# A change to a kernel

A Trainium2 kernel in Tile. Each change is traced through the code before it is run; then its result is given, and at the end why.

## The inputs

The reference program's inputs, by name, type and shape:

~~~text
x: float32 [32, 64, 256]
ctx_2048: float32 [32, 64, 256]
mask_BxS2_bk0: bool [32, 64]
L0_attn_Wq: float32 [256, 256]
L0_attn_bq: float32 [256]
L0_attn_Wk: float32 [256, 64]
L0_attn_bk: float32 [64]
L0_attn_Wv: float32 [256, 64]
L0_attn_bv: float32 [64]
L0_attn_Wo: float32 [256, 256]
L0_attn_bo: float32 [256]
L0_attn_alpha: float32 [16]
L0_xattn_gamma: float32 []
L0_ffn_Wr: float32 [8, 256]
L0_ffn_Wg: float32 [8, 176, 256]
L0_ffn_Wu: float32 [8, 176, 256]
L0_ffn_Wd: float32 [8, 256, 176]
L0_ffn_Wsg: float32 [352, 256]
L0_ffn_Wsu: float32 [352, 256]
L0_ffn_Wsd: float32 [256, 352]
L1_attn_W_in: float32 [1288, 256]
L1_attn_conv_w: float32 [768, 4]
L1_attn_conv_b: float32 [768]
L1_attn_dt_bias: float32 [8]
L1_attn_A_log: float32 [8]
L1_attn_D: float32 [8]
L1_attn_norm_weight: float32 [512]
L1_attn_W_out: float32 [256, 512]
L1_xattn_norm_w: float32 [256]
L1_xattn_wq: float32 [256, 256]
L1_xattn_wk: float32 [256, 256]
L1_xattn_wv: float32 [256, 256]
L1_xattn_wo: float32 [256, 256]
L1_xattn_wg: float32 [256, 256]
L1_ffn_gate_w: float32 [8, 256]
L1_ffn_w1: float32 [704, 256]
L1_ffn_w3: float32 [704, 256]
L1_ffn_w2: float32 [256, 704]
L1_ffn_a1: float32 [8, 16, 256]
L1_ffn_b1: float32 [8, 704, 16]
L1_ffn_a3: float32 [8, 16, 256]
L1_ffn_b3: float32 [8, 704, 16]
L1_ffn_a2: float32 [8, 16, 704]
L1_ffn_b2: float32 [8, 256, 16]
~~~

## The kernel

This version passes the check below. Parts that the changes do not touch are left out, as marked.

~~~python
import math
from contextlib import ExitStack
import numpy as np
import concourse.bass as bass
import concourse.tile as tile
from concourse import mybir
from concourse._compat import with_exitstack
F32 = mybir.dt.float32
F32R = mybir.dt.float32r
U8 = mybir.dt.uint8
I32 = mybir.dt.int32
AF = mybir.ActivationFunctionType
ALU = mybir.AluOpType
AX = mybir.AxisListType
PSUM = bass.MemoryType.PSUM
DRAM = bass.MemoryType.DRAM
MUL, ADD, SUB, MAX, MIN = ALU.mult, ALU.add, ALU.subtract, ALU.max, ALU.min
P = 128
B, S, D = 32, 64, 256
NT = B * S // P
NB = 4
TPB = NT // NB
BT = TPB * P
NEG = -1.0e30
LN_EPS = 1e-5
E0, F0, FS0 = 8, 176, 352
EF = E0 * F0
FT = EF + FS0
NFC = (FT + P - 1) // P
F1 = 704
NF1 = (F1 + P - 1) // P
_OFF, C_W = {}, 0
for _n, _w in (
    ("cos", 16), ("sin", 8), ("nsin", 8), ("caus", 64), ("hm", 8), ("gm", 4), ("ones2", 32),
    ("tri", 64), ("after", P), ("id", P), ("lt", 64), ("selA", P), ("selB", P),
    ("mA", 1), ("mB", 1), ("jm", 4), ("two", P), ("ahead", 64), ("selb", P),
):
    _OFF[_n] = (C_W, C_W + _w)
    C_W += _w
def _bc(ap, axis, n):
    ap = ap.unsqueeze(axis)
    shape = list(ap.shape)
    shape[axis] = n
    return ap.to_broadcast(shape)
def _interleave(programs, width, lag=1):
    waiting, running, since = list(programs), [], lag
    while waiting or running:
        if waiting and len(running) < width and (since >= lag or not running):
            ready, g = waiting[0] if isinstance(waiting[0], tuple) else (None, waiting[0])
            if ready is None or ready():
                waiting.pop(0)
                running.append(g)
                since = 0
            else:
                assert running
        for g in list(running):
            if next(g, "end") == "end":
                running.remove(g)
        since += 1
def _after(ready, program):
    while not ready():
        yield
    yield from program
UPTO = 6
B1, W1, L1 = 2, 10, 3
L4, L5, W5 = 2, 2, 11
I5 = 9
A3, R3 = 4, 3
W2, L2, G2 = 4, 8, (4, 4)
@with_exitstack
def decoder_kernel(ctx: ExitStack, tc: tile.TileContext, a, out):
    nc = tc.nc
    mm = nc.tensor.matmul
    tt = nc.vector.tensor_tensor
    gtt = nc.gpsimd.tensor_tensor
    const = ctx.enter_context(tc.tile_pool(name="const", bufs=1))
    res = ctx.enter_context(tc.tile_pool(name="res", bufs=1))
    sm = ctx.enter_context(tc.tile_pool(name="sm", bufs=3))
    dram = ctx.enter_context(tc.tile_pool(name="dram", bufs=1, space=DRAM))
    banks = {}
    def use_psum(phase, name, **bufs):
        banks.clear()
        for tag, n in bufs.items():
            banks[tag] = phase.enter_context(
                tc.tile_pool(name=f"{name}{tag}", bufs=n, space=PSUM)
            )
    def ps1(name, tag="s"):
        return banks[tag].tile([P, 512], F32, tag=tag, name=name)
    def ps2(name, tag="d"):
        return banks[tag].tile([P, 2, 512], F32, tag=tag, name=name)
    def split(hi, lo, src, hi_engine=nc.gpsimd, lo_engine=nc.gpsimd):
        if hi_engine is nc.scalar:
            nc.scalar.copy(hi, src)
        else:
            hi_engine.tensor_copy(hi, src)
        lo_engine.tensor_tensor(lo, src, hi, SUB)
    def fetch(parts, src, stage, lo_engine=nc.gpsimd, scale=None):
        shape = list(src.shape)
        s = stage[0:shape[0], 0:int(np.prod(shape[1:]))]
        if len(shape) == 3:
            s = s.rearrange("p (k n) -> p k n", k=shape[1])
        nc.sync.dma_start(out=s, in_=src)
        if scale is not None:
            scale(s)
        split(*parts, s, nc.scalar, lo_engine)
    def mm3(o, terms, start=True, stop=True, again=False):
        n = len(terms)
        for k, ((lh, ll), (rh, rl)) in enumerate(terms):
            for f, (x, y) in enumerate(((ll, rh), (lh, rl), (lh, rh))):
                mm(
                    o, lhsT=x, rhs=y, start=start and k == 0 and f == 0,
                    stop=stop and k == n - 1 and f == 2, skip_group_check=again,
                )
    def use_table(name):
        tc.keep_in_program_order(nc.scalar.preload_act_table_set(name))
    def use_exp():
        use_table("natural_log_exp_and_others")
    def use_silu():
        use_table("silu_and_others")
    def rsqrt_of(dst, src, eps, scale=1.0):
        nc.scalar.activation(dst, src, AF.Ln, bias=eps, scale=scale)
        nc.scalar.activation(dst, dst, AF.Exp, scale=-0.5)
    use_exp()
    cst = const.tile([P, C_W], F32, name="cst")
    nc.sync.dma_start(out=cst, in_=a["consts"])
    K = {n: cst[:, lo:hi] for n, (lo, hi) in _OFF.items()}
    ident, hmask, tri = K["id"], K["hm"], K["tri"]
    def exact(pool, n):
        t = pool.tile([P, P], F32R, name=n + "r")
        nc.scalar.copy(t, K[n])
        return t
    def spread(name, w, pool):
        n = a[w].shape[0]
        t = pool.tile([P, n], F32, name=name)
        nc.sync.dma_start(out=t, in_=a[w].partition_broadcast(P))
        return t
    eps_ln = const.tile([P, 1], F32, name="eps_ln")
    nc.vector.memset(eps_ln, LN_EPS)
    eps_rms = const.tile([P, 1], F32, name="eps_rms")
    nc.vector.memset(eps_rms, 1e-6)
    ngamma = spread("gamma", "L0_gamma", const)
    nc.vector.tensor_scalar(ngamma, ngamma, -1.0, None, MUL)
    xt = [res.tile([P, D], F32, name=f"x{i}") for i in range(NT)]
    xTh = [res.tile([P, 2, BT], F32R, name=f"xTh{i}") for i in range(NB)]
    xTl = [res.tile([P, 2, BT], F32R, name=f"xTl{i}") for i in range(NB)]
    def xT_of(blk, k, s=slice(None)):
        return xTh[blk][:, k, s], xTl[blk][:, k, s]
    def halves(w, *idx):
        return w[0][idx], w[1][idx]
    def ln_stats(t, mv):
        st = sm.tile([P, 6], F32, name="ln_st")
        nc.vector.bn_stats(st, t)
        nc.vector.bn_aggr(mv, st)
    def ln_apply(i, t, mean, rstd):
        nc.vector.tensor_scalar(xt[i], t, mean, rstd, SUB, MUL)
    def transpose_x(i):
        blk, j = divmod(i, TPB)
        pt = ps1("pt_x")
        for k in range(2):
            nc.tensor.transpose(pt[:, k * P:(k + 1) * P], xt[i][:, k * P:(k + 1) * P], ident)
        yield
        v = pt[:, 0:2 * P].rearrange("p (k t) -> p k t", k=2)
        h = xTh[blk][:, :, j * P:(j + 1) * P]
        nc.scalar.copy(h, v)
        yield
        tt(xTl[blk][:, :, j * P:(j + 1) * P], v, h, SUB)
    def layernorm(i, t, transposed=True):
        mv = sm.tile([P, 2], F32, name="ln_mv")
        ln_stats(t, mv)
        yield
        rs = sm.tile([P, 1], F32, name="ln_rs")
        rsqrt_of(rs, mv[:, 1:2], eps_ln)
        yield
        ln_apply(i, t, mv[:, 0:1], rs)
        if transposed:
            yield
            yield from transpose_x(i)
    def rsqrt_newton(dst, v, n):
        half = sm.tile([P, n], I32, name="rq_half")
        nc.vector.tensor_scalar(half, v.bitcast(I32), 1, None, ALU.arith_shift_right)
        nc.vector.tensor_scalar(dst.bitcast(I32), half, -1.0, float(0x5F3759DF), MUL, ADD)
        u = sm.tile([P, n], F32, name="rq_u")
        for _ in range(3):
            nc.vector.scalar_tensor_tensor(u, dst, -0.5, dst, MUL, MUL)
            tt(u, u, v, MUL)
            nc.vector.scalar_tensor_tensor(dst, u, 1.5, dst, ADD, MUL)
    def layernorm_block(blk, ts, transposed=True):
        mv = sm.tile([P, TPB, 2], F32, name="ln_mv4")
# ... lines 189 to 191 left out
        rs = sm.tile([P, TPB], F32, name="ln_rs4")
        v = sm.tile([P, TPB], F32, name="ln_v4")
        nc.vector.tensor_scalar(v, mv[:, :, 1], LN_EPS, None, ADD)
        rsqrt_newton(rs, v, TPB)
        for j in range(TPB):
            ln_apply(blk * TPB + j, ts[j], mv[:, j, 0:1], rs[:, j:j + 1])
            yield
            if transposed:
                yield from transpose_x(blk * TPB + j)
    def ranks(pool, scratch, sc, n):
        gt, eq = scratch.rearrange("p (a n e j) -> a p n e j", a=2, e=8, j=8)
        of_j = _bc(sc, 2, 8)
        of_e = _bc(sc, 3, 8)
        tt(gt, of_j, of_e, ALU.is_gt)
        tt(eq, of_j, of_e, ALU.is_equal)
        tt(eq, eq, _bc(K["lt"].rearrange("p (e j) -> p e j", e=8), 1, n), MUL)
        tt(gt, gt, eq, ADD)
        rk = pool.tile([P, n, 8], F32, name="rk")
        nc.vector.tensor_reduce(rk, gt, AX.X, ADD)
        return rk
    def router_logits(pool, stage, blk, wr):
# ... lines 213 to 220 left out
        lg = pool.tile([P, TPB, 8], F32, name="lg")
# ... lines 222 to 224 left out
    def dump():
        for i in range(NT):
            nc.sync.dma_start(out=out[i * P:(i + 1) * P, :], in_=xt[i])
    NR = 3
    layer0 = ctx.enter_context(ExitStack())
    w2p = layer0.enter_context(tc.tile_pool(name="w2p", bufs=1))
    cps, cms, xss = [], [], []
    def init2():
        for n in range(NR):
            cps.append(w2p.tile([P, 4, 4, D], F32R, name=f"cp{n}"))
            cms.append(w2p.tile([P, 2, 4, 4, 32], F32, name=f"cm{n}"))
            xss.append(w2p.tile([P, 4, D], F32R, name=f"xs{n}"))
# ... lines 237 to 256 left out
    dcs = [dram.tile([P, 8, 3, D], F32, name=f"dc{n}") for n in range(2)]
    def stack_context(pool, n, dq):
        parts = [pool.tile([P, D], F32R, name=f"c{k}", bufs=1) for k in "hl"]
        fetch(
            parts,
            a["ctx"][n * 1024:(n + 1) * 1024, :]
            .rearrange("(p d) q -> p d q", d=8)[:, dq, :],
            pool.tile([P, D], F32, name="cn", bufs=1),
        )
        for c, v in enumerate((parts[0], parts[0], parts[1])):
            nc.sync.dma_start(out=dcs[n][:, dq, c, :], in_=v.bitcast(F32))
    def ctx2(i):
# ... lines 269 to 276 left out
        cT = w2p.tile([P, 2, P], F32, name="cT")
# ... lines 278 to 286 left out
    with ExitStack() as phase:
        w0p = phase.enter_context(tc.tile_pool(name="w0p", bufs=1))
        use_psum(phase, "p1", s=8)
        wk = phase.enter_context(tc.tile_pool(name="p1", bufs=B1))
        st = phase.enter_context(tc.tile_pool(name="st1", bufs=2))
        def stage():
            return st.tile([P, 512], F32, name="stg")
        def load_split(name, src, n, lo_engine):
            h = w0p.tile([P, 2, n], F32R, name=name + "h")
            lo = w0p.tile([P, 2, n], F32R, name=name + "l")
            for k in range(2):
                fetch((h[:, k], lo[:, k]), src[:, k, :], stage(), lo_engine)
            return h, lo
        def load_xT(blk, at, n, lo_engine):
            f = slice(at, at + n)
            parts = xTh[blk][:, :, f], xTl[blk][:, :, f]
            fetch(
                parts,
                a["xT"].rearrange("(k p) t -> p k t", p=P)[:, :, blk * BT + at:blk * BT + at + n],
                stage(), lo_engine,
            )
        def load_x(i):
            nc.sync.dma_start(out=xt[i], in_=a["x"][i * P:(i + 1) * P, :])
        wqkv = load_split("wqkv", a["L0_qkv"].rearrange("(k p) n -> p k n", p=P), 384, nc.vector)
        load_xT(0, 0, P, nc.vector)
        bias = w0p.tile([P, 640], F32R, name="bias")
# ... lines 313 to 321 left out
        caus = w0p.tile([P, 8, S], F32R, name="caus")
# ... lines 323 to 326 left out
        NV = 2 * (17 // L1 + 2)
        vbd = []
        for n in range(NV):
            t = w0p.tile([P, 2, 32], F32, name=f"vbd{n}")
            nc.gpsimd.memset(t, 0.0)
            vbd.append(t)
        def prepare():
            for i in range(2, TPB):
                load_x(i)
            yield
            for blk in range(1, NB):
                for at in range(0, BT, 2 * P):
                    load_xT(blk, at, 2 * P, nc.vector)
                for i in range(blk * TPB, (blk + 1) * TPB):
                    load_x(i)
# ... lines 342 to 353 left out
        def tile1(i):
# ... lines 355 to 371 left out
            sq = wk.tile([P, 20, 16], F32, name="sq", tag="scr")
            nc.scalar.activation(sq.rearrange("p h d -> p (h d)"), pq[:, 0:320], AF.Square)
            yield
            rn = sm.tile([P, 20], F32, name="rn")
# ... lines 376 to 384 left out
            qk = wk.tile([P, 20, 16], F32, name="qk")
            tt(qk, pq[:, 0:320].rearrange("p (h d) -> p h d", d=16), _bc(rn, 2, 16), MUL)
            yield
            ro = wk.tile([P, 20, 16], F32, name="ro")
            tt(ro, qk, _bc(K["cos"], 1, 20), MUL)
            cr = wk.tile([P, 20, 8, 2], F32, name="cr", tag="scr")
# ... lines 391 to 396 left out
            qx = wk.tile([P, 4, 2, 4, 16], F32R, name="qx")
            kx = wk.tile([P, 2, 2, 64], F32R, name="kx")
# ... lines 399 to 418 left out
            kT = wk.tile([P, 2 * P], F32, name="kT")
            nc.scalar.copy(kT, ptk[:, 0:2 * P])
            qT = wk.tile([P, 2, 4, S], F32R, name="qT")
# ... lines 422 to 426 left out
            kbd = wk.tile([P, 2, 2, 4, S], F32R, name="kbd")
# ... lines 428 to 434 left out
            for b in range(2):
                psc = ps1("psc")
                mm(psc, lhsT=idr, rhs=caus.rearrange("p h s -> p (h s)"), start=True, stop=False)
                for p in range(2):
                    for v in range(2):
                        mm(
                            psc[:, p * 256:(p + 1) * 256],
                            lhsT=qT[:, b, 2 * p:2 * p + 2, :].rearrange("p i q -> p (i q)"),
                            rhs=kbd[:, v, b].rearrange("p g s -> p (g s)"),
                            start=False, stop=v == 1 and p == 1,
                        )
                sc.append(psc.rearrange("p (h s) -> p h s", s=S))
            yield
            pr = wk.tile([P, 2, 8, S], F32, name="pr")
            mx = sm.tile([P, 2, 8], F32, name="mx")
# ... lines 450 to 456 left out
            for b in range(2):
                ppt.append(ps1("ppt"))
                for c in range(4):
                    nc.tensor.transpose(
# ... lines 461 to 465 left out
            prT = wk.tile([P, 2, 4, P], F32, name="prT")
# ... lines 467 to 482 left out
            R = wk.tile([P, 256], F32, name="R")
# ... lines 484 to 486 left out
            yf = wk.tile([P, 2, 2, S], F32, name="yf")
# ... lines 488 to 494 left out
            yh = wk.tile([P, 2, P], F32R, name="yh")
            yl = wk.tile([P, 2, P], F32R, name="yl")
# ... lines 497 to 506 left out
            t = wk.tile([P, D], F32, name="t")
            tt(t, po[:, 0:D], xt[i], ADD)
            yield from layernorm(i, t, transposed=False)
        _interleave([tile1(0), prepare()] + [tile1(i) for i in range(1, NT)], W1 + 1, L1)
    if UPTO == 1:
        return dump()
# ... lines 513 to 515 left out
    def size3(c):
        return min(P, FT - c * P)
    def both(pool, name, *shape):
        return [pool.tile([P, *shape], F32R, name=name + n) for n in "hl"]
    def load3(c, pool, stage):
        m = size3(c)
        f = slice(c * P, c * P + m)
        gu, wd = both(pool, f"gu{c}", 2, 2, m), both(pool, f"wd{c}", D)
        w3[c] = gu, wd
        for n, w in enumerate(("L0_g", "L0_u")):
            src = a[w].rearrange("(k p) n -> p k n", p=P)[:, :, f]
            fetch(halves(gu, slice(None), n), src, stage(), nc.vector)
            yield
        fetch(halves(wd, slice(0, m)), a["L0_d"][f, :], stage())
        yield
    def start3():
        w3e = layer3.enter_context(tc.tile_pool(name="w3e", bufs=1, side="right"))
        def stage():
            return w3e.tile([P, D], F32, name="stg3e", bufs=2)
        wr = both(w3e, "wr3", 2, 8)
        oh = w3e.tile([P, EF], F32R, name="oh")
        wT = [w3e.tile([P, BT], F32R, name=f"wT{blk}") for blk in range(NB)]
        wx = [w3e.tile([P, TPB, 64], F32R, name=f"wx{n}") for n in range(2)]
        e3.update(wr=wr, oh=oh, wT=wT, wx=wx, pool=w3e)
        for t in [oh] + wT + wx:
            nc.gpsimd.memset(t.bitcast(F32), 0.0)
            yield
        fetch(wr, a["L0_r"].rearrange("(k p) n -> p k n", p=P), stage())
        yield
        for n in range(0, EF, D):
            f = slice(n, min(n + D, EF))
            s = stage()[0:8, 0:f.stop - n]
            nc.sync.dma_start(out=s, in_=a["onehot"][:, f])
            for r in (0, 32):
                nc.scalar.copy(oh[r:r + 8, f], s)
            yield
        for c in range(EARLY3):
            yield from load3(c, w3e, stage)
    def scratch3():
        return e3["pool"].tile([P, BT], F32, name="scr3")
    def router3(wk, scratch, blk):
        lg = yield from router_logits(wk, scratch, blk, e3["wr"])
        mx = wk.tile([P, TPB], F32, name="rt_mx")
        nc.vector.tensor_reduce(mx, lg, AX.X, MAX)
        ex = wk.tile([P, TPB, 8], F32, name="rt_ex")
        tt(ex, lg, _bc(mx, 2, 8), SUB)
        yield
        nc.scalar.activation(ex, ex, AF.Exp)
        yield
        den = wk.tile([P, TPB], F32, name="rt_den")
        nc.vector.tensor_reduce(den, ex, AX.X, ADD)
        nc.vector.reciprocal(den, den)
        tt(ex, ex, _bc(den, 2, 8), MUL)
        rk = ranks(wk, scratch(), ex, TPB)
        sel = wk.tile([P, TPB, 8], F32, name="rt_sel")
        nc.vector.tensor_scalar(sel, rk, 1.5, None, ALU.is_lt)
        tt(ex, ex, sel, MUL)
        w = e3["wx"][blk % 2]
        split(w[:, :, 0:8], w[:, :, 32:40], ex)
        yield
        pw = ps1("pwT")
        for j in range(TPB):
            nc.tensor.transpose(pw[0:64, j * P:(j + 1) * P], w[:, j].bitcast(F32), ident)
        nc.scalar.copy(e3["wT"][blk][0:64], pw[0:64])
        yield
    with ExitStack() as phase:
        use_psum(phase, "p2", d=2, sS=2, sW=1, s=1)
        wk2 = phase.enter_context(tc.tile_pool(name="p2", bufs=2))
        isq = 1.0 / math.sqrt(8.0)
        done2, ln2 = set(), set()
        def tile2(i):
            assert i < NR or i - NR in done2
            cp, cm, xs = cps[i % NR], cms[i % NR], xss[i % NR]
            xhl = wk2.tile([P, 2, D], F32R, name="xhl")
            split(xhl[:, 0], xhl[:, 1], xt[i], nc.scalar)
            dx = dram.tile([P, 3, D], F32, name=f"dx{i}")
# ... lines 592 to 601 left out
            nm = wk2.tile([P, 2, 4, 4], F32, name="nm")
# ... lines 603 to 613 left out
                            AX.X, MAX, negate=True,
                        )
                    yield
            nmx = wk2.tile([P, 2, 4, 4, 2], F32R, name="nmx")
            split(nmx[:, :, :, :, 0], nmx[:, :, :, :, 1], nm)
            pm = ps1("pm")
            for c in range(2):
                nc.tensor.transpose(
                    pm[0:32, c * P:(c + 1) * P],
                    nmx[:, c].bitcast(F32).rearrange("p a j v -> p (a j v)"), ident,
                )
            ms = wk2.tile([32, D], F32, name="ms")
            nc.scalar.copy(ms, pm[0:32, 0:D])
            for g in range(4):
                nc.sync.dma_start(
                    out=xs[96:104, g, :].bitcast(F32), in_=ms[8 * g:8 * g + 8, :]
                )
            for _ in range(G2[1]):
                yield
            pw = ps1("pw", "sW")
            def weigh(es, j):
                for k in range(2):
                    for g in range(4):
                        mm(
                            pw[32 * g:32 * g + 32, j // 3 * D:(j // 3 + 1) * D],
                            lhsT=cm[:, k, g, j, :], rhs=es[g // 2][:, g % 2, k, :],
                            start=j % 3 == 0 and k == 0, stop=j >= 2 and k == 1,
                        )
            before = None
            for j in range(4):
                es = []
                for gg in range(2):
                    pT = ps2("pT")
                    for q in range(2):
                        g = 2 * gg + q
                        for k in range(2):
                            mm(
                                pT[:, q, k * D:(k + 1) * D],
                                lhsT=cp[:, g, j, k * P:(k + 1) * P], rhs=xs[:, g, :],
                                start=True, stop=True,
                            )
                    e = wk2.tile([P, 2, 2, D], F32, name="e", bufs=5)
                    nc.scalar.activation(
                        e.rearrange("p q k f -> p q (k f)"), pT, AF.Exp, scale=isq
                    )
                    es.append(e)
                    yield
                if before is not None:
                    weigh(*before)
                before = (es, j)
            weigh(*before)
            done2.add(i)
            if i + NR < NT:
                ctx2(i + NR)
            ab = wk2.tile([P, 2, D], F32, name="ab")
            nc.scalar.copy(ab.rearrange("p n q -> p (n q)"), pw)
            yield
            pD = ps1("pD")
            for n in range(2):
                mm(pD[:, 0:D], lhsT=K[("selA", "selB")[n]], rhs=ab[:, n], start=n == 0, stop=n == 1)
            rd = wk2.tile([P, D], F32, name="rd")
            nc.scalar.activation(rd, pD[:, 0:D], AF.Ln)
            nc.scalar.activation(rd, rd, AF.Exp, scale=-1.0)
            u = wk2.tile([P, D], F32, name="u2")
            tt(u, pD[:, 0:D], rd, MUL)
            nc.vector.scalar_tensor_tensor(rd, u, 2.0, rd, SUB, MUL)
            o = wk2.tile([P, D], F32, name="o2")
            gtt(o, ab[:, 1], K["mB"].to_broadcast([P, D]), MUL)
            nc.vector.scalar_tensor_tensor(o, ab[:, 0], K["mA"], o, MUL, ADD)
            yield
            gtt(o, o, rd, MUL)
            yield
            nc.vector.scalar_tensor_tensor(xt[i], o, ngamma, xt[i], MUL, ADD)
            yield from layernorm(i, xt[i])
            ln2.add(i)
        programs = [tile2(i) for i in range(NT)]
        programs.insert(A3, start3())
        for n, blk in enumerate(range(NB - 1)):
            at = min((blk + 1) * TPB + R3, NT + 1 + n)
            programs.insert(at, _after(
                lambda n=(blk + 1) * TPB: ln2 >= set(range(n)),
                router3(wk2, scratch3, blk),
            ))
        _interleave(programs, W2, L2)
    if UPTO <= 2:
        return dump()
    layer0.close()
    with ExitStack() as phase:
        w3p = phase.enter_context(tc.tile_pool(name="w3p", bufs=1))
        wk = phase.enter_context(tc.tile_pool(name="p3", bufs=2))
        use_psum(phase, "p3", d=2, sA=2, s=2)
        oh, wT = e3["oh"], e3["wT"]
        def stage():
            return wk.tile([P, D], F32, name="stg3", bufs=6)
        def rest3():
            for c in range(EARLY3, NFC):
                for _ in load3(c, w3p, stage):
                    pass
                yield
        def block3(blk):
            acc = [ps1("acc3", "sA") for _ in range(2)]
            late = []
            def down(c, m, h):
                for n in range(2):
                    f = slice(n * P, (n + 1) * P)
                    mm3(
                        acc[n], [(halves(w3[c][1], slice(0, m), f), h)],
                        start=c == 0, stop=c == NFC - 1,
                    )
            for c in range(NFC):
                m = min(P, FT - c * P)
                f = slice(c * P, c * P + m)
                pg = ps2("pg")
                for w in range(2):
                    mm3(pg[0:m, w, :], [
                        (halves(w3[c][0], slice(None), w, k), xT_of(blk, k)) for k in range(2)
                    ])
                routed = c * P < EF
                if routed:
                    pw = ps1("pwb")
                    mm(pw, lhsT=oh[:, f], rhs=wT[blk], start=True, stop=True)
                sg = wk.tile([P, BT], F32, name="sg")
                nc.scalar.activation(sg[0:m], pg[0:m, 0, :], AF.Silu)
                h = wk.tile([P, BT], F32, name="h", bufs=3)
                tt(h[0:m], pg[0:m, 1, :], sg[0:m], MUL)
                if routed:
                    tt(h[0:m], pw[0:m], h[0:m], MUL)
                hx = [wk.tile([P, BT], F32R, name=f"h{n}", bufs=3) for n in "hl"]
                split(hx[0][0:m], hx[1][0:m], h[0:m], nc.scalar)
                late.append((c, m, (hx[0][0:m], hx[1][0:m])))
                if len(late) > 2:
                    down(*late.pop(0))
                yield
            for u in late:
                down(*u)
            dT = wk.tile([P, 2, BT], F32, name="dT")
            for n in range(2):
                nc.scalar.copy(dT[:, n], acc[n])
            yield
            ts = []
            for j in range(TPB):
                pt = ps1("pt3")
                for n in range(2):
                    nc.tensor.transpose(
                        pt[:, n * P:(n + 1) * P], dT[:, n, j * P:(j + 1) * P], ident
                    )
                t = xt[blk * TPB + j]
                tt(t, pt[:, 0:D], t, ADD)
                ts.append(t)
                yield
            yield from layernorm_block(blk, ts)
        last = router3(wk, scratch3, NB - 1)
        for _ in range(3):
            next(last)
        use_silu()
        loads = rest3()
        next(loads)
        blocks = [block3(blk) for blk in range(NB)]
        def first_block():
            for _ in blocks[0]:
                next(loads, None)
                yield
        _interleave([first_block(), last] + blocks[1:], 3, NFC)
    layer3.close()
    if UPTO <= 3:
# ... lines 779 to 782 left out
    def size6(c):
        return min(P, F1 - c * P)
    def load6(c, pool, stage):
        m = size6(c)
# ... lines 787 to 801 left out
        yield
    e6, blocks4 = {}, []
    layer6 = ctx.enter_context(ExitStack())
    def start6():
        blocks4[-1].close()
        w6e = layer6.enter_context(tc.tile_pool(name="w6e", bufs=1, side="right"))
        def stage():
            return w6e.tile([P, D], F32, name="stg6e")
        wr6, a13 = both(w6e, "wr6", 2, 8), both(w6e, "a13", 2, 2, P)
        sel = w6e.tile([P, 5, P], F32R, name="sel6")
        rT = w6e.tile([P, BT], F32R, name="rT")
        rts = [w6e.tile([P, TPB, 32], F32R, name=f"rt6{n}") for n in range(2)]
        e6.update(wr=wr6, a13=a13, sel=sel, rT=rT, rts=rts)
        for t in rts:
            nc.gpsimd.memset(t.bitcast(F32), 0.0)
        fetch(wr6, a["L1_r"].rearrange("(k p) n -> p k n", p=P), stage())
        yield
        for n in range(2):
            src = a["L1_a13"][n].rearrange("(k p) n -> p k n", p=P)
            fetch(halves(a13, slice(None), n), src, stage())
            yield
        for n in range(5):
            s = stage()[:, 0:P]
            nc.sync.dma_start(out=s, in_=a["choices"][:, n * P:(n + 1) * P])
            nc.scalar.copy(sel[:, n], s)
            yield
        for c in range(EARLY6):
            yield from load6(c, w6e, stage)
    def router6(wk, stage, blk):
        lg = yield from router_logits(wk, stage, blk, e6["wr"])
        rt = e6["rts"][blk % 2]
        mx = sm.tile([P, TPB], F32, name="rt_mx")
        nc.vector.tensor_reduce(mx, lg, AX.X, MAX)
        ex = wk.tile([P, TPB, 8], F32, name="rt_ex")
        tt(ex, lg, _bc(mx, 2, 8), SUB)
        yield
        nc.scalar.activation(ex, ex, AF.Exp)
        rk = ranks(wk, stage(), lg, TPB)
        yield
        w = wk.tile([P, 2, TPB], F32, name="rt_w")
        for n in range(2):
            oh = rt[:, :, 8 * n:8 * n + 8]
            nc.vector.tensor_scalar(oh, rk, float(n), None, ALU.is_equal)
            g = wk.tile([P, TPB, 8], F32, name="rt_g")
            tt(g, ex, oh, MUL)
            nc.vector.tensor_reduce(w[:, n], g, AX.X, ADD)
        den = wk.tile([P, TPB], F32, name="rt_den")
        tt(den, w[:, 0], w[:, 1], ADD)
        nc.vector.reciprocal(den, den)
        tt(w, w, _bc(den, 1, 2), MUL)
        for n in range(2):
            split(rt[:, :, 16 + 2 * n], rt[:, :, 17 + 2 * n], w[:, n])
        for _ in range(4):
            yield
        pw = ps1("pwT6")
        for j in range(TPB):
            nc.tensor.transpose(pw[0:32, j * P:(j + 1) * P], rt[:, j].bitcast(F32), ident)
        nc.scalar.copy(e6["rT"][32 * blk:32 * blk + 32], pw[0:32])
        yield
    with ExitStack() as phase:
        w4p = phase.enter_context(tc.tile_pool(name="w4p", bufs=1))
        wk = phase.enter_context(tc.tile_pool(name="p4", bufs=2))
        blocks4 += [ExitStack() for _ in range(NB)]
        xbcs, szs = [None] * NB, [None] * NB
        for n in reversed(range(NB)):
            pool = blocks4[n].enter_context(tc.tile_pool(name=f"b4{n}", bufs=1, side="right"))
            xbcs[n] = pool.tile([P, 6, BT], F32, name=f"xbc{n}")
            szs[n] = pool.tile([P, TPB, 512], F32, name=f"sz{n}")
        use_psum(phase, "p4", s=8)
        def load_split4(pool, name, src, k, n, scale=None):
            h = pool.tile([P, k, n], F32R, name=name + "h")
            lo = pool.tile([P, k, n], F32R, name=name + "l")
            for kk in range(k):
                for at in range(0, n, 512):
                    f = slice(at, min(at + 512, n))
                    by = scale and (lambda s, kk=kk: scale(s, kk))
                    fetch(
                        (h[:, kk, f], lo[:, kk, f]), src[kk * P:(kk + 1) * P, f],
                        wk.tile([P, 512], F32, name="stg4", tag="cv", bufs=4), scale=by,
                    )
            return h, lo
        win = load_split4(w4p, "win", a["L1_in"], 2, 1288)
        convw = w4p.tile([P, 6, 5], F32, name="convw")
# ... lines 885 to 888 left out
        nw = w4p.tile([P, 4], F32, name="nw")
        nc.sync.dma_start(out=nw, in_=a["L1_nw"].rearrange("(k p) -> p k", p=P))
        def by_nw(s, k):
            nc.vector.tensor_scalar(s, s, nw[:, k:k + 1], None, MUL)
        wout = load_split4(w4p, "wout", a["L1_out"], 4, D, by_nw)
        after, idr = exact(w4p, "after"), exact(w4p, "id")
        ahead = w4p.tile([P, 8, S], F32R, name="ahead")
        nc.gpsimd.tensor_copy(ahead, _bc(K["ahead"], 1, 8))
        vs = w4p.tile([P, NT, 8], F32, name="dtv")
        dts = vs
        dax = [w4p.tile([P, NT, 8], F32R, name=f"da{n}") for n in "hl"]
        stage_of, used4, done4 = [0] * NB, set(), set()
        def stage():
            return wk.tile([P, BT], F32, name="scr", bufs=1)
        def in_project(blk):
            for c in range(6):
# ... lines 905 to 909 left out
                cv = wk.tile([P, 8, S], F32, name="cv", bufs=4)
# ... lines 911 to 958 left out
        def tile4(i):
# ... lines 960 to 962 left out
            ra = [wk.tile([P, 8, S], F32R, name=f"ra{n}", tag="cv", bufs=4) for n in "hl"]
# ... lines 964 to 976 left out
            xs = wk.tile([P, P], F32, name="xs4")
# ... lines 978 to 987 left out
            xdt = wk.tile([P, 4, 2, 64], F32, name="xdt")
# ... lines 989 to 993 left out
            seg = wk.tile([P, 8, S], F32, name="seg")
            nc.scalar.activation(seg, pc.rearrange("p (h l) -> p h l", h=8), AF.Exp)
            xsk = wk.tile([P, 4, 2, 64], F32, name="xsk")
# ... lines 997 to 1013 left out
            y = wk.tile([P, 512], F32, name="y4")
# ... lines 1015 to 1019 left out
            ms = sm.tile([P, 4], F32, name="ms4")
# ... lines 1021 to 1034 left out
            yT = [wk.tile([P, 4, P], F32R, name=f"yT{n}") for n in "hl"]
# ... lines 1036 to 1045 left out
            t = wk.tile([P, D], F32, name="t4")
            tt(t, po[:, 0:D], xt[i], ADD)
            yield from layernorm(i, t)
            done4.add(i)
        w5, blocks, done5 = {}, {}, set()
        def weights5():
            nx = w4p.tile([P, 2], F32, name="nx")
            nc.sync.dma_start(out=nx, in_=a["L1_nx"].rearrange("(k p) -> p k", p=P))
            flat = [w.rearrange("p k n -> p (k n)") for w in win]
            def by_nx(s):
                for k in range(2):
                    nc.vector.tensor_scalar(s[:, k], s[:, k], nx[:, k:k + 1], None, MUL)
            for n, name in enumerate("kqvog"):
                w5[name] = [
                    w[:, n * 512:(n + 1) * 512].rearrange("p (k n) -> p k n", k=2) for w in flat
                ]
                fetch(
                    w5[name], a[f"L1_{name}"].rearrange("(k p) n -> p k n", p=P),
                    xbcs[0][:, n], nc.vector, by_nx if name in "gq" else None,
                )
                yield
        def start5():
            for n in range(NB - 1):
                blocks4[n].close()
            pool = phase.enter_context(tc.tile_pool(name="p5", bufs=2))
            w5["pool"] = pool
            mk = stage()[:, 0:NT * S // 4].bitcast(I32).rearrange("p (i s) -> p i s", i=NT)
            by_b = a["mask"].rearrange("(i b) s -> b i s", b=2)
            for b in range(2):
                nc.sync.dma_start(out=mk[64 * b:64 * b + 64], in_=by_b[b].partition_broadcast(64))
            mf = pool.tile([P, NT, S], F32, name="mf", tag="kT5")
            nc.vector.tensor_copy(mf, mk.bitcast(U8))
            anyk = pool.tile([P, NT], F32, name="anyk", bufs=1)
            nc.vector.tensor_reduce(anyk, mf, AX.X, MAX)
            mrow = pool.tile([P, NT, S], F32R, name="mrow", bufs=1)
# ... lines 1081 to 1088 left out
            for n in range(9):
                t = pool.tile([P, 8, 32], F32, name=f"vbd5{n}", bufs=1)
                nc.gpsimd.memset(t, 0.0)
                vbd.append(t)
        def project5(blk):
            cT = [w5["pool"].tile([P, 2, BT], F32R, name=f"cT{n}") for n in "hl"]
            qT = w5["pool"].tile([P, 2, BT], F32, name="qT5")
            kT = w5["pool"].tile([P, 2, BT], F32, name="kT5")
# ... lines 1097 to 1101 left out
            yield
            assert done4 >= set(range((blk + 1) * TPB))
            for dst, w, src in ((kT, w5["k"], cT), (qT, w5["q"], (xTh[blk], xTl[blk]))):
                for c in range(2):
# ... lines 1106 to 1115 left out
        def tile5(i):
# ... lines 1117 to 1124 left out
            rx = sm.tile([P, 4], F32, name="rx", bufs=10)
            nc.scalar.activation(stage()[:, 0:D], xt[i], AF.Square, accum_out=rx[:, 0:1])
            kbd = w5["pool"].tile([P, 2, 2, 8, S], F32, name="kbd5")
# ... lines 1128 to 1134 left out
            yield
            vb = [vbd[(2 * i + b) % len(vbd)] for b in range(2)]
            for b in range(2):
                for h in range(2):
# ... lines 1139 to 1150 left out
            for c in range(2):
                psc.append(ps1("psc5"))
                mm(psc[c], lhsT=w5["selb"], rhs=_bc(w5["mrow"][:, i, :], 1, 8), start=True, stop=False)
                for b in range(2):
# ... lines 1155 to 1161 left out
            pr = [wk.tile([P, 8, S], F32, name="pr5", tag=t) for t in ("seg", "xdt")]
            mx = sm.tile([P, 2, 8], F32, name="mx")
# ... lines 1164 to 1172 left out
            for c in range(2):
                ppt.append(ps1("ppt5"))
                for n in range(4):
                    nc.tensor.transpose(
# ... lines 1177 to 1180 left out
            prT = [wk.tile([P, 4, P], F32, name="prT5", tag=t) for t in ("xsk", "y4")]
# ... lines 1182 to 1185 left out
            for c in range(2):
                for b in range(2):
                    for n in range(4):
                        o = c * P + 64 * b
                        mm(
                            pav[32 * n:32 * n + 32, o:o + 64],
                            lhsT=vb[b][:, 4 * c + n, :], rhs=prT[c][:, n, 64 * b:64 * b + 64],
                            start=True, stop=True,
                        )
                for n in range(4):
                    mm(
                        pav[32 * n:32 * n + 32, (2 + c) * P:(3 + c) * P],
                        lhsT=K["ones2"], rhs=prT[c][:, n, :], start=True, stop=True,
                    )
            yield
            R = wk.tile([P, 512], F32, name="R5", tag="cv", bufs=4)[:, 0:2 * P]
            nc.scalar.activation(R, pav[:, 2 * P:4 * P], AF.Ln)
            nc.scalar.activation(R, R, AF.Exp, scale=-1.0)
            yield
            yf = wk.tile([P, 4, P], F32, name="yf5", tag="cv", bufs=4)[:, 0:2]
            flat = "p c t -> p (c t)"
            tt(yf.rearrange(flat), pav[:, 0:2 * P], R, MUL)
            yield
            yx = [wk.tile([P, 4, P], F32R, name=f"y5{n}", tag=f"yT{n}")[:, 0:2] for n in "hl"]
            nc.scalar.copy(yx[0], yf)
            yield
            gtt(yx[1], yf, yx[0], SUB)
            yield
            s = slice(j * P, (j + 1) * P)
            pg = ps1("pg5")
            mm3(pg[:, 0:D], [
                (xT_of(blk, k, s), halves(w5["g"], slice(None), k)) for k in range(2)
            ])
            yield
            gate = wk.tile([P, 512], F32, name="gate", tag="cv", bufs=4)[:, 0:D]
            nc.vector.tensor_scalar(gate, pg[:, 0:D], rx[:, 3:4], 87.0, MUL, MIN)
            yield
            nc.scalar.activation(gate, gate, AF.Exp)
            nc.scalar.activation(gate, gate, AF.Ln, bias=1.0)
            nc.scalar.activation(gate, gate, AF.Exp, scale=-1.0)
            po = ps1("po5")
            mm3(po[:, 0:D], [
                (halves(yx, slice(None), k), halves(w5["o"], slice(None), k)) for k in range(2)
            ])
            yield
            t = wk.tile([P, D], F32, name="t5", tag="t4")
            nc.vector.scalar_tensor_tensor(
                t, po[:, 0:D], w5["anyk"][:, i:i + 1], gate, MUL, MUL
            )
            tt(t, t, xt[i], ADD)
            yield from layernorm(i, t)
            done5.add(i)
        def at_block(blk, c):
            return lambda: stage_of[blk] >= c
        def first(done, n):
            return lambda: done >= set(range(n))
        _interleave([in_project(0)] + [
            (at_block(blk - 1, 4), in_project(blk)) for blk in range(1, NB)
        ], 2)
        use_exp()
        nc.scalar.activation(na, na, AF.Exp)
        nc.vector.tensor_scalar(na, na, -1.0, None, MUL)
        steps(0, 2)
        steps(2, NT)
        programs = [tile4(i) for i in range(NT)]
        programs.insert(I5, (first(used4, TPB), weights5()))
        programs.append((first(used4, 3 * TPB), start5()))
        programs.append(project5(0))
        for blk in range(NB):
            programs.append((lambda blk=blk: blk in blocks, tile5(blk * TPB)))
            if blk + 1 < NB:
                programs.append((first(done4, (blk + 2) * TPB), project5(blk + 1)))
            if blk == 0:
                programs.append((first(used4, NT), start6()))
            programs += [tile5(i) for i in range(blk * TPB + 1, (blk + 1) * TPB)]
            if blk:
                programs.append(_after(first(done5, blk * TPB), router6(wk, stage, blk - 1)))
        _interleave(programs, W5, L5)
    if UPTO <= 5:
        return dump()
    with ExitStack() as phase:
        w6p = phase.enter_context(tc.tile_pool(name="w6p", bufs=1))
        wk = phase.enter_context(tc.tile_pool(name="p6", bufs=2))
        use_psum(phase, "p6", d=2, sA=2, s=2)
        def stage():
            return wk.tile([P, D], F32, name="stg6")
        def chosen(blk, n):
            q = slice(32 * blk, 32 * blk + 32)
            p = ps1("pch")
            mm(p, lhsT=e6["sel"][q, n, :], rhs=e6["rT"][q], start=True, stop=True)
            return p
        def prologue6(blk, got):
            xa = wk.tile([P, 2, BT], F32, name="xa", bufs=1)
            for n in range(2):
                p = ps1("pxa")
                mm3(p, [(halves(e6["a13"], slice(None), n, k), xT_of(blk, k)) for k in range(2)])
                nc.scalar.mul(xa[:, n], p, 2.0)
                yield
            for name, which in (("xm1", OH1), ("xm21", OH21)):
                p = chosen(blk, which)
                got[name] = [wk.tile([P, 2, BT], F32R, name=name + n) for n in "hl"]
                for n in range(2):
                    xm = wk.tile([P, BT], F32, name="xm", bufs=1)
                    tt(xm, p, xa[:, n], MUL)
                    split(got[name][0][:, n], got[name][1][:, n], xm, nc.scalar)
                    yield
            for name, which in (("cw1", CW1), ("cw2", CW2)):
                p = chosen(blk, which)
                got[name] = wk.tile([P, BT], F32, name=name)
                nc.scalar.copy(got[name], p)
                yield
        def block6(blk, got):
            pa2 = [ps1("pa2", "sA") for _ in range(2)]
            acc = wk.tile([P, NF1, BT], F32, name="acc", bufs=1)
            ph, gx = {}, {}
            def A(c, n):
                m, (w13, b13, _, _) = size6(c), w6[c]
                if n == 0:
                    ph[c] = ps2("ph")
                o = ph[c][0:m, n, :]
                mm3(o, [
                    (halves(w13, slice(None), n, k), xT_of(blk, k)) for k in range(2)
                ] + [(halves(b13, slice(None), n), halves(got["xm1"], slice(None), n))])
            def C(c):
                m, (w13, b13, _, _) = size6(c), w6[c]
                for n in range(2):
                    mm3(ph[c][0:m, n, :], [
                        (halves(b13, slice(None), n), halves(got["xm21"], slice(None), n))
                    ], start=False, again=True)
            def act(c, n):
                m = size6(c)
                sg = wk.tile([P, BT], F32, name="sg6")
                nc.scalar.activation(sg[0:m], ph[c][0:m, 0, :], AF.Silu)
                g = acc[0:m, c] if n == 0 else wk.tile([P, BT], F32, name="g6", bufs=1)[0:m]
                tt(sg[0:m], ph[c][0:m, 1, :], sg[0:m], MUL)
                tt(g, sg[0:m], got[("cw1", "cw2")[n]][0:m], MUL)
                x = [wk.tile([P, BT], F32R, name=f"g6{k}{n}") for k in "hl"]
                split(x[0][0:m], x[1][0:m], g, nc.scalar)
                gx[c, n] = x[0][0:m], x[1][0:m]
                if n:
                    tt(acc[0:m, c], acc[0:m, c], g, ADD)
            def E(c):
                m = size6(c)
                for n in range(2):
                    mm3(
                        pa2[n], [(halves(w6[c][2], slice(0, m)), gx.pop((c, n)))],
                        start=c == 0, stop=c == NF1 - 1,
                    )
            for c in range(NF1 + 2):
                if c < NF1:
                    A(c, 0)
                if 0 < c <= NF1:
                    C(c - 1)
# ... lines 1339 to 1348 left out
            for n, which in enumerate((OH1, OH2)):
                p = chosen(blk, which)
                r = wk.tile([P, BT], F32, name="lr", tag="sg6")
                nc.scalar.mul(r, p, 2.0)
                tt(r, pa2[n], r, MUL)
                low.append(r)
            lr = wk.tile([P, BT], F32, name="g6", bufs=1)
            tt(lr, low[0], low[1], ADD)
            lx = [wk.tile([P, BT], F32R, name=f"g6{k}0") for k in "hl"]
            split(*lx, lr, nc.scalar)
            po = [ps1("po6", "sA") for _ in range(2)]
            for c in range(NF1):
                m = size6(c)
                x = [wk.tile([P, BT], F32R, name=f"g6{k}1") for k in "hl"]
# ... lines 1363 to 1373 left out
            dT = wk.tile([P, 2, BT], F32, name="xa", bufs=1)
# ... lines 1375 to 1378 left out
            for j in range(TPB):
# ... lines 1380 to 1385 left out
                tt(t, pt[:, 0:D], t, ADD)
                ts.append(t)
                yield
            yield from layernorm_block(blk, ts, transposed=False)
            for i in range(blk * TPB, (blk + 1) * TPB):
                nc.sync.dma_start(out=out[i * P:(i + 1) * P, :], in_=xt[i])
        got = [{} for _ in range(NB)]
        last = router6(wk, lambda: wk.tile([P, BT], F32, name="sg6"), NB - 1)
        for n, _ in enumerate(prologue6(0, got[0])):
            if n < 4:
                next(last)
        use_silu()
        b2 = both(w6p, "b2", D)
        def rest6():
            for c in range(EARLY6, NF1):
                for _ in load6(c, w6p, stage):
                    pass
                yield
            fetch(b2, a["L1_b2"], stage())
        loads = rest6()
        next(loads)
        before = None
        for blk in range(NB):
            main = block6(blk, got[blk])
            programs = [main]
            if blk == 0:
                programs = [loads, main, last]
            if blk + 1 < NB:
                programs.append(prologue6(blk + 1, got[blk + 1]))
            _interleave(programs, 3)
def _consts():
    c = np.zeros((P, C_W), np.float32)
    def put(name, v):
        lo, hi = _OFF[name]
        c[:, lo:hi] = v
# ... lines 1421 to 1449 left out
def _choices():
    r, m = np.arange(32)[:, None], np.arange(P)[None, :]
    first, second = r == m // 16, r == 8 + m // 16
    own = [first, second, second.astype(np.float32) - first]
    own += [np.broadcast_to(r // 2 == n, (32, P)) for n in (8, 9)]
    return np.tile(np.concatenate(own, axis=1).astype(np.float32), (4, 1))
# ... lines 1456 to 1494 left out
def kernel(**inputs):
    import concourse.bacc as bacc
    from concourse.bass_utils import run_bass_kernel_spmd
    arrays = _arrays({k: np.asarray(v) for k, v in inputs.items()})
    nc = bacc.Bacc("TRN2", target_bir_lowering=False, num_devices=1)
    a = {
        n: nc.dram_tensor(f"in_{n}", v.shape, mybir.dt.from_np(v.dtype), kind="ExternalInput").ap()
        for n, v in arrays.items()
    }
    out = nc.dram_tensor("out_0", (B * S, D), F32, kind="ExternalOutput").ap()
# ... lines 1505 to 1509 left out
~~~

## The check

Each version is built for the chip and then run in the instruction-level simulator with its race detector on. The run must end, and the outputs must be finite and agree with the reference within bounds. A version can fail by a data race, a semaphore race, a deadlock, NaN or inf, wrong values, a read of memory that it has not written, or a refusal by the build. The simulator fills memory that was never written with NaN and refuses most reads of bytes that still belong to an earlier tile. Tile gives a tile its slot at its first write; tiles of one tag take their slots in the order in which the code first writes them, while other ready work may be reordered; a deadlock over slots is found when the kernel is built.

## Change 1, to the kernel above

~~~diff
--- before.py
+++ after.py
@@ -42,30 +42,31 @@
     shape = list(ap.shape)
     shape[axis] = n
     return ap.to_broadcast(shape)
-def _interleave(programs, width, lag=1):
-    waiting, running, since = list(programs), [], lag
-    while waiting or running:
+def _interleave(programs, width, lag=1, aside=()):
+    waiting, running, since, aside = list(programs), [], lag, list(aside)
+    beside = []
+    while waiting or running or aside or beside:
         if waiting and len(running) < width and (since >= lag or not running):
             ready, g = waiting[0] if isinstance(waiting[0], tuple) else (None, waiting[0])
             if ready is None or ready():
                 waiting.pop(0)
                 running.append(g)
                 since = 0
-            else:
-                assert running
-        for g in list(running):
-            if next(g, "end") == "end":
-                running.remove(g)
+        for x in list(aside):
+            if x[0]():
+                aside.remove(x)
+                beside.append(x[1])
+        assert running or beside
+        for some in running, beside:
+            for g in list(some):
+                if next(g, "end") == "end":
+                    some.remove(g)
         since += 1
-def _after(ready, program):
-    while not ready():
-        yield
-    yield from program
 UPTO = 6
 B1, W1, L1 = 2, 10, 3
 L4, L5, W5 = 2, 2, 11
 I5 = 9
-A3, R3 = 4, 3
+A3 = 2
 W2, L2, G2 = 4, 8, (4, 4)
 @with_exitstack
 def decoder_kernel(ctx: ExitStack, tc: tile.TileContext, a, out):
@@ -686,15 +687,14 @@
             nc.vector.scalar_tensor_tensor(xt[i], o, ngamma, xt[i], MUL, ADD)
             yield from layernorm(i, xt[i])
             ln2.add(i)
-        programs = [tile2(i) for i in range(NT)]
-        programs.insert(A3, start3())
-        for n, blk in enumerate(range(NB - 1)):
-            at = min((blk + 1) * TPB + R3, NT + 1 + n)
-            programs.insert(at, _after(
+        _interleave([tile2(i) for i in range(NT)], W2, L2, [
+            (lambda: len(ln2) >= A3, start3())
+        ] + [
+            (
                 lambda n=(blk + 1) * TPB: ln2 >= set(range(n)),
                 router3(wk2, scratch3, blk),
-            ))
-        _interleave(programs, W2, L2)
+            ) for blk in range(NB - 1)
+        ])
     if UPTO <= 2:
         return dump()
     layer0.close()
@@ -1258,9 +1258,12 @@
             if blk == 0:
                 programs.append((first(used4, NT), start6()))
             programs += [tile5(i) for i in range(blk * TPB + 1, (blk + 1) * TPB)]
-            if blk:
-                programs.append(_after(first(done5, blk * TPB), router6(wk, stage, blk - 1)))
-        _interleave(programs, W5, L5)
+        _interleave(programs, W5, L5, [
+            (
+                lambda n=(blk + 1) * TPB: e6 and done5 >= set(range(n)),
+                router6(wk, stage, blk),
+            ) for blk in range(NB - 1)
+        ])
     if UPTO <= 5:
         return dump()
     with ExitStack() as phase:
~~~

### Trace

1. The diff, in order.
- `_interleave` gains `aside`, a list of (condition, program) pairs. A pair whose condition holds moves to `beside`, outside `width` and `lag`. The assertion becomes `running or beside`, and `_after` goes.
- `A3, R3 = 4, 3` becomes `A3 = 2`.
- Phase 2: `start3` leaves the list for `len(ln2) >= 2`, and `router3` 0 to 2 wait on `ln2`. This touches pools `w3e` and `p2`, PSUM tag `s` (one bank), and `e3["wx"]`.
- Phases 4 and 5: `router6` 0 to 2 move aside, on `e6 and done5 >= ...`. This touches `wk`, tag `scr` (one slot), PSUM `s` (8 banks), and `e6["rts"]`.

2. Does the new loop end, with every program run? It continues while any of the four lists holds something. If the last tile ends in a round, `running` is empty next round, but the aside conditions are evaluated before `assert running or beside`. With `ln2` complete through tile 11, router 2's condition is true by then. Iteration uses copies (`list(aside)`, `list(some)`), so removal skips nothing. The default `n=` binds per comprehension item, and `router3(wk2, scratch3, blk)` is evaluated per item. No program is lost.

3. Names: `_after` had two users in phase 2 and phase 5, both removed; `R3` had one, also removed. The third `_interleave` call shape, as in `_interleave(programs, 3)` and `..., 3, NFC)`, takes the default `aside=()`. Nothing dangles in the printed lines.

4. Phase 2 and `assert i < NR or i - NR in done2`. Starts are at least L2 = 8 rounds apart: `since` is set to 0, then raised once each round. Tiles 0 to 3 start no earlier than rounds 0, 8, 16 and 24, as before, because `start3` stood at index 4. Tile 3 needs tile 0 in `done2` after 24 rounds, and the old order met that. Tile 4 now starts from round 32 rather than after `start3`; it needs tile 1, started at 8, again a gap of at least 24. Middle case 9 against 6 and last case 15 against 12 have three intervals too. All tiles yield alike in the printed body, so the assertion holds, and `ctx2(i + NR)` still follows `done2.add(i)`.

5. Is `e3` filled before a router reads it? `start3` begins after tiles 0 and 1 are done. Its first step does `e3.update(...)`; seven steps zero `oh`, four `wT` and two `wx`; the eighth fetches `wr`. Router 0 waits for tiles 2 and 3. Tiles of equal yield count started 8 apart end at least 8 apart, so tile 3 ends at least 16 rounds after tile 1. `wr` and `wx` are therefore written in code before `split(w[:, :, 0:8], w[:, :, 32:40], ex)`. Tile's tracked dependencies then order the engines. `oh` is first read in phase 3.

6. Does `start3` end before `w3[c]` is read? The loop leaves only with `beside` empty, so every `load3` for `c < EARLY3` has been emitted before `rest3`. The pool `w3e` opens on the right side with the same left pools (`w2p`, `p2`) alive as before; the peak holds the same pools.

7. `wx[blk % 2]`: routers 0 and 2 share index 0. Between their starts lie tiles 4 to 11, at least 64 rounds of 8-round starts. Router 3 is in phase 3, after router 1's last access. `scr3` has one slot and only routers use it; neighbouring routers are four tiles, 32 rounds, apart. `router_logits` is partly left out and its exact yields are not known.

8. PSUM tag `s` in phase 2 has one bank. `transpose_x` writes, yields, then ACT and DVE read. Another program's `pm`, `pD` or `pwT` may come between; its PE write waits for those reads, which in the printed `transpose_x` need no later PE result. The Trainium skill says TensorE and another engine must not meet in one bank and quadrant; the tile release orders them. No cycle appears.

9. Phase 5: is `e6` complete when it becomes truthy? `start6`'s first step, without a yield between, makes the tiles, updates `e6`, zeroes `rts` and fetches `wr6`. `router6` reads only `wr`, `rts` and `rT`, the last written by its own copy into `32 * blk` rows. An empty `e6` is falsy. The start partitions 0, 32 and 64 are as before, and row block 96 is left to `last`.

10. Does `done5 >= set(range(4))` cover the router's data? `done5.add(i)` follows `yield from layernorm(i, t)`, which writes `xTh` and `xTl`. Routers 0, 1, 2 wait for tiles 0-3, 0-7 and 0-11. The old code used `first(done5, blk * TPB)` with `router6(..., blk - 1)`, the same sets.

11. Removing routers from the list tightens `tile5` starts. Does that hurt `vbd[(2 * i + b) % len(vbd)]`, nine buffers? Tile i+4, b=1 has index 2i+9, equal to tile i, b=0. Old gap from tile 9 to 13: 9, 10, 11, router, 12, 13, five intervals, at least 10 rounds. New: four intervals, at least 8. Tile 1 to 5 still has `project5(2)` between, so five. If code overwrites before tile i's `pav` matmul is emitted, Tile keeps that wrong order. Lines 1139 to 1185 are partly left out, so the yields between write and read cannot be counted. Printed stages are scores, maximum and exponent, transposes, copies; that is not evidently more than 8 rounds. The place stays open.

12. `rx` has `bufs=10`, last read at `gate`. Tile 5 to 15 spans eleven intervals, at least 22 rounds, and a late slot means waiting rather than overwriting. Tag `scr` has one slot: `router6` takes `ranks(wk, stage(), lg, TPB)` and finishes with it inside one step, while `tile5`'s `Square` writes and ends. Those printed uses cannot hold each other. `router_logits` takes `stage` in unseen lines.

13. `rts[blk % 2]` for routers 0 and 2: eight tiles between, at least 16 rounds, against four waiting yields plus a few others before the transposes. `last` in phase 6 uses index 1 after router 1 is exhausted.

14. Weighing: new operands are none; only emission order moves. Ranked first is `vbd` reuse at 8 rounds, which would give wrong values, then a slot cycle on `scr`. Neither follows from printed lines. The riskiest new access by printed code is `router3` reading `e3["wr"]`, closed by the 16 rounds that `since >= lag` sets between tiles 1 and 3. The forecast is that the version passes, with a reserve for `vbd`.

Verdict before the run: it passes the check (chance of passing: 66 in 100).

### Result

The version passed the check.

## Why change 1 passed

A near version read memory that it had not written, or went out of bounds:

~~~text
RuntimeError: Attempt to read data for sbuf tensor wr3l_3487 (id: 571) accessed memory that's potentially conflicting with
  - pr_2108 (line 449, id: 401)
~~~

From that version to this one:

~~~diff
--- before.py
+++ after.py
@@ -67,5 +67,5 @@
 L4, L5, W5 = 2, 2, 11
 I5 = 9
-A3, R3 = 4, 3
+A3 = 2
 W2, L2, G2 = 4, 8, (4, 4)
 @with_exitstack
~~~

The fragile place is `router3` 0 reading `e3["wr"]`. The rule, from the code, is that `start3` must have reached its fetch of `wr` before the router's reads are emitted. `start3` first clears `[oh] + wT + wx`, seven tiles with a yield after each, and fetches `wr` in its eighth step.

With `A3 = 2` its condition `len(ln2) >= A3` holds after tiles 0 and 1. Router 0 needs tiles 0 to 3. Tiles start at least `L2` = 8 rounds apart and yield alike in the printed lines, so the router begins at least 16 rounds later.

With `A3 = 4`, both conditions become true in the same round. `start3` and router 0 then advance side by side, so the router can pass its reads before the eighth step. The message fits: `wr3l` was read while its bytes still belonged to phase 1's `pr`. The router's exact reading step lies in left-out lines.

The original kernel used `A3, R3 = 4, 3`, but as list positions: `start3` stood at index 4 and router 0 at index 7, at least 24 rounds later.

On a chip. No chip run of this version is shown, and a pass in the simulator leaves that open.

The trace in hindsight. The forecast was right. Step 5 decided it: seven clearing steps, fetch in the eighth, at least 16 rounds between tiles 1 and 3. Step 14 named the same access as the riskiest. It credited `since >= lag`; the value of `A3` supplies the two tiles that this multiplies. The `vbd` doubt of step 11 (four intervals, 8 rounds) and the `scr` doubt of step 12 are settled for the check only; both rested on left-out lines, as did the router's yield count in step 7.

To carry over. When start conditions replace list positions for cooperative programs, count the producer's yields up to the write that the consumer needs, and compare them with the smallest number of rounds between the two conditions. Filling a dictionary with tiles does not write them.
